# A change to a kernel

A Trainium2 kernel in Tile. Each change is traced through the code before it is run; then its result is given, and at the end why.

## The inputs

From the reference program:

~~~python
kernel_name = 'mk_seq_postln_d1_jaxref_r4_f3922a'
_drawn_inputs = setup_inputs
def setup_inputs(seed: int=0):
    np.random.seed(seed)
    _w = jnp.asarray
    def _L0_attn_setup():
        import jax, jax.numpy as jnp
        import numpy as np
        B, SEQ, EMBED, HEADS = (1, 1024, 1024, 16)
        HEAD_DIM = EMBED // HEADS
        ROT = 64
        MASKED_BIAS = -1000000000.0
        def _rotate_every_two(x):
            x1 = x[..., ::2]
            x2 = x[..., 1::2]
            return jnp.stack((-x2, x1), axis=-1).reshape(x.shape)
        def _apply_rope(x, sin, cos):
            sin = jnp.repeat(sin, 2, axis=-1)[None, :, None, :]
            cos = jnp.repeat(cos, 2, axis=-1)[None, :, None, :]
            return x * cos + _rotate_every_two(x) * sin
        key = jax.random.key(seed)
        ks = jax.random.split(key, 5)
        s = 0.02
        return {'hidden_states': jax.random.normal(ks[0], (B, SEQ, EMBED), jnp.float32), 'w_q': jax.random.normal(ks[1], (EMBED, EMBED), jnp.float32) * s, 'w_k': jax.random.normal(ks[2], (EMBED, EMBED), jnp.float32) * s, 'w_v': jax.random.normal(ks[3], (EMBED, EMBED), jnp.float32) * s, 'w_out': jax.random.normal(ks[4], (EMBED, EMBED), jnp.float32) * s}
    _L0_attn_in = _L0_attn_setup()
    def _L0_ffn_setup():
        import jax, jax.numpy as jnp
        import numpy as np
        key = jax.random.key(seed)
        k1, k2, k3 = jax.random.split(key, 3)
        B, S, D_in, D_out = (4, 512, 1024, 1024)
        x = jax.random.normal(k1, (B, S, D_in), dtype=jnp.float32)
        weight = jax.random.randint(k2, (D_out, D_in), -32, 32, dtype=jnp.int32).astype(jnp.int8)
        scales = (jax.random.uniform(k3, (D_out,), dtype=jnp.float32) * 0.002 + 0.0005).astype(jnp.float16)
        return {'x': x, 'weight': weight, 'scales': scales}
    _L0_ffn_in = _L0_ffn_setup()
    _d = {'L0_attn_hidden_states': _L0_attn_in['hidden_states'], 'L0_attn_w_q': _L0_attn_in['w_q'], 'L0_attn_w_k': _L0_attn_in['w_k'], 'L0_attn_w_v': _L0_attn_in['w_v'], 'L0_attn_w_out': _L0_attn_in['w_out'], 'L0_ffn_weight': _L0_ffn_in['weight'], 'L0_ffn_scales': _L0_ffn_in['scales']}
    _x0 = _d['L0_attn_hidden_states']
    _d['L0_attn_hidden_states'] = jax.random.normal(jax.random.fold_in(jax.random.key(seed), 1), (4, 512, 1024), dtype=_x0.dtype)
    del _x0
    return _d
def setup_inputs(seed=0):
    import zlib
    import numpy as np
    out = dict(_drawn_inputs(seed))
    spreads = {}
    factors = {}
    for name, (base, spread) in spreads.items():
        noise = np.random.default_rng([zlib.crc32(name.encode()), seed]).standard_normal(out[name].shape)
        drawn = base * np.exp(spread * noise) if base else spread * noise
        out[name] = jnp.asarray(drawn.astype(out[name].dtype))
    for name, factor in factors.items():
        out[name] = (out[name] * factor).astype(out[name].dtype)
    return out
~~~

## The kernel

This version passes the check below. Lines that stand in the diff are not repeated here, as marked.

~~~python
from contextlib import ExitStack
import concourse.bass as bass
import concourse.tile as tile
from concourse import mybir
from concourse.bass import ts
from concourse.masks import make_identity
from concourse._compat import with_exitstack
FP = mybir.dt.float32
FR = mybir.dt.float32r
HP = mybir.dt.float16
I8 = mybir.dt.int8
I32 = mybir.dt.int32
AF = mybir.ActivationFunctionType
ALU = mybir.AluOpType
AX = mybir.AxisListType
P = 128
B, S, E, H, D = 4, 512, 1024, 16, 64
NC = E // P
NHP = H // 2
NI = S // P
EPS = 1e-5
SCALE = 0.125
MASKED = -1.0e9 * SCALE
KEPT = 3.4028234e38
# ... lines 25 to 30 stand in the diff
    tc: tile.TileContext,
    xT: bass.AP,
    x: bass.AP,
    wq: bass.AP,
    wk: bass.AP,
    wv: bass.AP,
    wo: bass.AP,
    w8: bass.AP,
    scales: bass.AP,
    cos: bass.AP,
    sin: bass.AP,
    out: bass.AP,
# ... lines 43 to 235 stand in the diff
        if first == p and c == 0:
            oprod[g, p] = pool.tile([P, 512], FP, tag=tag, name=f"y_{g}_{p}")
        ps = oprod[g, first]
# ... lines 239 to 245 stand in the diff
        )
        if c < 3:
# ... lines 248 to 271 stand in the diff
            norm(xa, f"a{rows[g][0]}")
    stp = ctx.enter_context(tc.tile_pool(name="st2", bufs=4))
    def norm(r, name, stats=None):
        if stats is None:
            stats = stp.tile([P, 2, 6], FP, tag="stats", name=f"stats_{name}")
            for n in range(2):
                nc.vector.bn_stats(stats[:, n, :], r[:, ts(n, 512)])
        mv = stp.tile([P, 2], FP, tag="mv", name=f"mv_{name}")
        nc.vector.bn_aggr(mv, stats)
        rstd = stp.tile([P, 1], FP, tag="rstd", name=f"rstd_{name}")
        nc.scalar.activation(rstd, mv[:, 1:2], AF.Sqrt, bias=eps_sb)
        nc.vector.reciprocal(rstd, rstd)
        nc.vector.tensor_scalar(r, r, mv[:, 0:1], rstd, ALU.subtract, ALU.mult)
    swap = [p ^ 1 for p in range(32)]
# ... lines 286 to 397 stand in the diff
                    return
                f()
                columns -= n
        probs, prT, stats, s_ps = {}, {}, {}, {}
        def scores(u):
            nmx = st1.tile([P, 2 * NI], FP, tag="nmx", name=f"nmx_{u}")
            den = st1.tile([P, 2 * NI], FP, tag="den", name=f"den_{u}")
            rden = st1.tile([P, 2 * NI], FP, tag="rden", name=f"rden_{u}")
            stats[u] = nmx, den, rden
            t = qk.pop(u)
            for g, blocks in enumerate(GROUPS):
                ps = pdp.tile([P, 2, 512], FP, tag="d", name=f"s_{u}_{g}")
                s_ps[u, g] = ps
                for i, at in blocks:
                    n = (i + 1) * P
                    for j in range(2):
                        rows = slice(j * D, (j + 1) * D)
                        nc.tensor.matmul(
                            ps[:, j, at : at + n],
                            lhsT=t[rows, 0, ts(i, P)],
                            rhs=t[rows, 1, :n],
                            start=True,
                            stop=True,
                        )
        def maxima(u, g):
            nmx, den, rden = stats[u]
            ps = s_ps[u, g]
            for i, at in GROUPS[g]:
                diag = ps[:, :, at + i * P : at + (i + 1) * P]
                nc.vector.tensor_tensor(diag, diag, mask.unsqueeze(1).to_broadcast([P, 2, P]), ALU.min)
            for i, at in GROUPS[g]:
                n = (i + 1) * P
                nc.vector.tensor_reduce(
                    nmx[:, 2 * i : 2 * i + 2], ps[:, :, at : at + n], AX.X, ALU.max, negate=True
                )
        def softmax(u, g):
            nmx, den, rden = stats[u]
            ps = s_ps.pop((u, g))
            blocks = GROUPS[g]
            pr = prp.tile([P, 2, WIDE[g]], FP, tag=f"pr{g}", name=f"pr_{u}_{g}")
            probs[u, g] = pr
            for i, at in blocks:
                n = (i + 1) * P
                for j in range(2):
                    m = 2 * i + j
                    nc.scalar.activation(
                        pr[:, j, at : at + n],
                        ps[:, j, at : at + n],
                        AF.Exp,
                        bias=nmx[:, m : m + 1],
                        accum_out=den[:, m : m + 1],
                    )
            i0, i1 = blocks[0][0], blocks[-1][0] + 1
            nc.vector.reciprocal(rden[:, 2 * i0 : 2 * i1], den[:, 2 * i0 : 2 * i1])
            for i, at in blocks:
                n = (i + 1) * P
                for j in range(2):
                    m = 2 * i + j
                    p = pr[:, j, at : at + n]
                    nc.gpsimd.tensor_scalar(p, p, rden[:, m : m + 1], 1.0, ALU.mult, ALU.mult)
        def transposes(u, g):
            if g == 0:
                prT[u] = prTp.tile([P, 2, NB, P], FP, tag="prT", name=f"prT_{u}")
            pr = probs.pop((u, g))
            ps = pdp.tile([P, 2, 4, P], FP, tag="d", name=f"t_{u}_{g}")
            for j in range(2):
# ... lines 464 to 485 stand in the diff
                    )
            o = otp.tile([P, S], FP, tag="ot", name=f"ot_{u}")
# ... lines 488 to 535 stand in the diff
            lo = rowp.tile([P, NC, P], FR, tag="x1lo", name=f"x1lo_{t}")
            x1T[t] = hi, lo
            for n in range(2):
                ps = ps_x.tile([P, 4, P], FP, tag="xT", name=f"xT_{t}_{n}")
                for c in range(4):
                    nc.tensor.transpose(ps[:, c, :], x_sb[t][:, ts(4 * n + c, P)], ident)
# ... lines 542 to 548 stand in the diff
            stats = stp.tile([P, 2, 6], FP, tag="stats", name=f"stats_f{t}")
            for n in range(2):
                o = ts(n, 512)
                ps = ps_f.tile([P, 512], FP, tag="f", name=f"f_{t}_{n}")
                for c in range(NC):
                    for part in (hi, lo):
                        nc.tensor.matmul(
                            ps,
                            lhsT=part[:, c, :],
                            rhs=wfv[:, c, o],
                            start=(c == 0 and part is hi),
# ... lines 560 to 569 stand in the diff
                    for c in range(4):
                        out_product(g, p, c, pjp, "pj")
        with tc.manual_schedule(engines={mybir.EngineType.PE}):
            for g in range(NG):
                ta, tb = rows[g]
                if g % 2 == 0 and g // 2 + 1 < B:
                    load_ao(g // 2 + 1)
                if g:
                    ffn(rows[g - 1][0])
                    if g + 1 < NG:
                        load_x(g + 1)
                part(g + 1, (1, 6))
                transpose_x1(tb)
                part(g + 1, (2,))
                if g == NG - 1:
                    transpose_x1(ta)
                ffn(tb)
                part(g + 1, (5,))
                if g < NG - 1:
                    transpose_x1(ta)
# ... lines 590 to 596 stand in the diff
    import numpy as np
    import concourse.bacc as bacc
    from concourse.bass_utils import run_bass_kernel_spmd
    def pairs(w):
        w = np.asarray(w).reshape(NHP, P, NC, P)
        return np.ascontiguousarray(w.transpose(0, 3, 2, 1))
    def rows(w):
        w = np.asarray(w).reshape(E, NC, P)
        return np.ascontiguousarray(w.transpose(2, 1, 0))
    x = np.asarray(L0_attn_hidden_states)
    inv_freq = np.float32(1.0) / np.float32(10000.0) ** (np.arange(0, D, 2, dtype=np.float32) / np.float32(D))
    angle = (np.arange(S, dtype=np.float32)[:, None] * inv_freq[None, :]).astype(np.float32)
    angle = np.tile(np.repeat(angle.T, 2, axis=0), (2, 1))
    sign = np.where(np.arange(P) % 2 == 0, -1.0, 1.0).astype(np.float32)[:, None]
    scale = np.array([SCALE, 1.0], dtype=np.float32)[None, :, None]
    arrays = {
        "xT": np.ascontiguousarray(x.reshape(B, S, NC, P).transpose(0, 3, 2, 1)),
# ... lines 614 to 620 stand in the diff
        "cos": np.ascontiguousarray(np.cos(angle)[:, None, :] * scale),
        "sin": np.ascontiguousarray((np.sin(angle) * sign)[:, None, :] * scale),
    }
    nc = bacc.Bacc("TRN2", target_bir_lowering=False, num_devices=1)
    args = [
        nc.dram_tensor(f"in_{name}", a.shape, mybir.dt.from_np(a.dtype), kind="ExternalInput").ap()
        for name, a in arrays.items()
    ]
    args.append(nc.dram_tensor("out_0", (B * S, E), FP, kind="ExternalOutput").ap())
    with tile.TileContext(nc) as tc:
        attention_ffn_kernel(tc, *args)
    r = run_bass_kernel_spmd(nc, [{f"in_{k}": a for k, a in arrays.items()}], core_ids=[0])
    return np.asarray(r.results[0]["out_0"]).reshape(B, S, E)
~~~

## The check

Each version is built for the chip and then run in the instruction-level simulator with its race detector on. The run must end, and the outputs must be finite and agree with the reference within bounds. A version can fail by a data race, a semaphore race, a deadlock, NaN or inf, wrong values, a read of memory that it has not written, or a refusal by the build. The simulator fills memory that was never written with NaN and refuses most reads of bytes that still belong to an earlier tile. Tile gives a tile its slot at its first write; tiles of one tag take their slots in the order in which the code first writes them, while other ready work may be reordered; a deadlock over slots is found when the kernel is built.

## Change 1, to the kernel above

~~~diff
--- before.py
+++ after.py
@@ -25,6 +25,9 @@
 ORDER = (1, 6, 2, 5, 3, 7, 4)
 WEIGHT = {1: "A11", 2: "A12", 3: "S4", 4: "A22", 5: "S1", 6: "S2", 7: "S3"}
 RIGHT = {1: "B11", 2: "B21", 3: "B22", 4: "T4", 5: "T1", 6: "T2", 7: "T3"}
+X12 = 2.0**-12
+LESS = 1.0 - 2.0**-13
+NT = 3 * NC
 @with_exitstack
 def attention_ffn_kernel(
     ctx: ExitStack,
@@ -43,193 +46,80 @@
 ):
     nc = tc.nc
     PSUM = bass.MemoryType.PSUM
-    ADD, SUB = ALU.add, ALU.subtract
+    RIGHT_SIDE = "right"
+    ADD, SUB, MUL = ALU.add, ALU.subtract, ALU.mult
     const = ctx.enter_context(tc.tile_pool(name="const", bufs=1))
-    fixed = ctx.enter_context(tc.tile_pool(name="fixed", bufs=1))
     ao = [tc.dram_tile([P, NHP, S], FP, name=f"ao_{b}") for b in range(B)]
-    wqk_s = [[tc.dram_tile([P, 4, 512], FP, name=f"ws_{w}_{m}") for m in range(4)] for w in range(2)]
     wo_s = [tc.dram_tile([P, 4, 512], FP, name=f"wos_{c}") for c in range(4)]
-    r1 = fixed.tile([P, 60 * 256], FP, name="r1")
-    va_sb = [fixed.tile([P, NHP, S], FP, name=f"va_{b}") for b in range(B)]
-    def at(kb, inner):
-        return r1[:, kb * 256 : kb * 256 + 4 * inner].rearrange("p (c o) -> p c o", c=4)
     def quarter(t, k, n):
         return t[:, 4 * k : 4 * k + 4, 256 * n : 256 * n + 256]
-    def right_sums(R, early=True, late=True):
-        if early:
-            nc.vector.tensor_tensor(R["T1"], R["B12"], R["B11"], SUB)
-            nc.vector.tensor_tensor(R["T2"], R["B22"], R["T1"], SUB)
-        if late:
-            R["T3"] = R["B12"]
-            nc.vector.tensor_tensor(R["T3"], R["B22"], R["B12"], SUB)
-            nc.vector.tensor_tensor(R["T4"], R["B21"], R["T2"], SUB)
+    def right_sums(R, which=(1, 2, 3, 4)):
+        for n in which:
+            a0, a1 = (("B12", "B11"), ("B22", "T1"), ("B22", "B12"), ("B21", "T2"))[n - 1]
+            a0, a1 = R[a0], R[a1]
+            if n == 3:
+                R["T3"] = R["B12"]
+            nc.vector.tensor_tensor(R[f"T{n}"], a0, a1, SUB)
     pjp = ctx.enter_context(tc.tile_pool(name="pj", bufs=2, space=PSUM))
     pds = ExitStack()
     pdp = pds.enter_context(tc.tile_pool(name="pd", bufs=3, space=PSUM))
-    pe = ExitStack()
     ident = const.tile([P, P], FP, name="ident")
     mask = const.tile([P, P], FP, name="mask")
     cos_sb = const.tile([P, 2, S], FP, name="cos_sb")
     sin_sb = const.tile([P, 2, S], FP, name="sin_sb")
     eps_sb = const.tile([P, 1], FP, name="eps_sb")
-    with tc.tile_pool(name="xv", bufs=2) as xvp, tc.tile_pool(name="tv", bufs=1) as tvp, tc.tile_pool(
-        name="ws", bufs=1
-    ) as wsp:
-        VA = {"A11": 0, "S2": 8, "A12": 16, "S4": 24, "S1": 32, "S3": 40, "A22": 48}
-        VA = {n: at(kb, 512) for n, kb in VA.items()}
-        A21 = VA["S3"]
-        rights = {}
-        def right_v(b):
-            t = xvp.tile([P, NC, S], FP, tag="xv", name=f"xv_{b}")
-            R = {f"B{k + 1}{n + 1}": quarter(t, k, n) for k in range(2) for n in range(2)}
-            for n in (1, 2, 4):
-                R[f"T{n}"] = tvp.tile([P, 4, 256], FP, tag=f"t{n}", name=f"tv{n}_{b}")
-            rights[b] = R
-            return t, R
-        t, R = right_v(0)
-        for k, blk in ((0, "A11"), (1, "A12")):
-            for c in range(4):
-                nc.sync.dma_start(out=t[:, 4 * k + c, :256], in_=xT[0, :, 4 * k + c, :256])
-                nc.sync.dma_start(out=VA[blk][:, c, :], in_=wv[:, 4 * k + c, :512])
-        nc.sync.dma_start(out=t[:, :, 256:], in_=xT[0, :, :, 256:])
-        nc.sync.dma_start(out=VA["A22"], in_=wv[:, 4:, 512:])
-        nc.sync.dma_start(out=A21, in_=wv[:, :4, 512:])
-        right_sums(R)
-        for h in range(2):
-            h = slice(2 * h, 2 * h + 2)
-            nc.vector.tensor_tensor(VA["S1"][:, h, :], A21[:, h, :], VA["A22"][:, h, :], ADD)
-            nc.vector.tensor_tensor(VA["S2"][:, h, :], VA["S1"][:, h, :], VA["A11"][:, h, :], SUB)
-        for h in range(2):
-            h = slice(2 * h, 2 * h + 2)
-            nc.vector.tensor_tensor(VA["S3"][:, h, :], VA["A11"][:, h, :], A21[:, h, :], SUB)
-            nc.vector.tensor_tensor(VA["S4"][:, h, :], VA["A12"][:, h, :], VA["S2"][:, h, :], SUB)
-        make_identity(nc, ident)
-        nc.gpsimd.memset(mask, KEPT)
-        nc.gpsimd.affine_select(
-            out=mask,
-            in_=mask,
-            pattern=[[-1, P]],
-            compare_op=ALU.is_ge,
-            fill=MASKED,
-            base=0,
-            channel_multiplier=1,
-        )
-        nc.gpsimd.memset(eps_sb, EPS)
-        def values_of(b):
-            R = rights.pop(b)
-            va = va_sb[b]
-            def at_va(h, n):
-                return va[:, 4 * h : 4 * h + 4, 256 * n : 256 * n + 256].rearrange(
-                    "p h (i d) -> p i h d", i=2
-                )
-            tiles, sums = {}, {}
-            for p in (1, 2, 4, 6, 5, 3, 7) if b == 0 else ORDER:
-                first = {2: 1}.get(p, p)
-                if first == p:
-                    tiles[p] = pdp.tile([P, 2, 512], FP, tag="d", name=f"pv_{b}_{p}")
-                ps = tiles[first]
-                for i in range(2):
-                    for c in range(4):
-                        nc.tensor.matmul(
-                            ps[:, i, :],
-                            lhsT=R[RIGHT[p]][:, c, ts(i, P)],
-                            rhs=VA[WEIGHT[p]][:, c, :],
-                            start=(first == p and c == 0),
-                            stop=(c == 3),
-                            skip_group_check=True,
-                        )
-                ps4 = ps.rearrange("p i (h d) -> p i h d", h=4)
-                if p == 1:
-                    sums["U"] = tvp.tile([P, 2, 512], FP, tag="u", name=f"vu_{b}")
-                    nc.scalar.copy(sums["U"], ps)
-                elif p == 2:
-                    nc.scalar.copy(at_va(0, 0), ps4)
-                elif p == 6:
-                    nc.vector.tensor_add(sums["U"], ps, sums["U"])
-                elif p == 5:
-                    sums["V"] = tvp.tile([P, 2, 512], FP, tag="v", name=f"vv_{b}")
-                    nc.vector.tensor_add(sums["V"], ps, sums["U"])
-                elif p == 3:
-                    nc.vector.tensor_add(at_va(0, 1), ps4, sums["V"].rearrange("p i (h d) -> p i h d", h=4))
-                elif p == 7:
-                    W = sums["W"] = tvp.tile([P, 2, 512], FP, tag="w", name=f"vw_{b}")
-                    nc.vector.tensor_add(W, ps, sums["U"])
-                    nc.vector.tensor_add(at_va(1, 1), ps4, sums["V"].rearrange("p i (h d) -> p i h d", h=4))
-                    if b == 0:
-                        nc.vector.tensor_add(
-                            at_va(1, 0), at_va(1, 0), W.rearrange("p i (h d) -> p i h d", h=4)
-                        )
-                elif b == 0:
-                    nc.scalar.copy(at_va(1, 0), ps4)
-                else:
-                    nc.vector.tensor_add(at_va(1, 0), ps4, sums["W"].rearrange("p i (h d) -> p i h d", h=4))
-        def weight_sums(name, blocks, dst):
-            w = wsp.tile([P, 4, 512], FP, tag="w", name=f"w_{name}")
-            for n, blk in enumerate(blocks):
-                o = w[:, n, :]
-                nc.gpsimd.dma_start(out=o.rearrange("p (c o) -> p c o", o=blk.shape[-1]), in_=blk)
-            r = wsp.tile([P, 4, 512], FP, tag="s", name=f"s_{name}")
-            for n, a0, a1, op in (
-                (0, w[:, 2], w[:, 3], ADD),
-                (1, r[:, 0], w[:, 0], SUB),
-                (2, w[:, 0], w[:, 2], SUB),
-                (3, w[:, 1], r[:, 1], SUB),
-            ):
-                nc.gpsimd.tensor_tensor(r[:, n], a0, a1, op)
-            nc.gpsimd.dma_start(out=dst, in_=r)
-        with tc.manual_schedule(engines={mybir.EngineType.PE}):
-            for b in range(B):
-                if b + 1 < B:
-                    t, R = right_v(b + 1)
-                    nc.sync.dma_start(out=t, in_=xT[b + 1])
-                if b == 0:
-                    nc.sync.dma_start(out=cos_sb, in_=cos)
-                    nc.sync.dma_start(out=sin_sb, in_=sin)
-                values_of(b)
-                if b + 1 < B:
-                    right_sums(R)
-                if b < 2:
-                    for m in range(2 * b, 2 * b + 2):
-                        for k, w in enumerate((wq, wk)):
-                            blocks = [w[2 * m + a][:, 4 * e : 4 * e + 4, :] for a in range(2) for e in range(2)]
-                            weight_sums(f"{'qk'[k]}{m}", blocks, wqk_s[k][m])
-                elif b == 2:
-                    for c in range(4):
-                        blocks = [
-                            wo[:, 4 * e + c : 4 * e + c + 1, ts(a, 512)] for a in range(2) for e in range(2)
-                        ]
-                        weight_sums(f"o{c}", blocks, wo_s[c])
-    late = ctx.enter_context(tc.tile_pool(name="late", bufs=1))
-    xp = ctx.enter_context(tc.tile_pool(name="x", bufs=4))
+    warm = pjp.tile([P, 512], FP, tag="pj", name="warm")
+    nc.vector.memset(sin_sb[:, 0, :], 0.0)
+    nc.tensor.matmul(warm, lhsT=sin_sb[:, 0, :P], rhs=sin_sb[:, 0, :], start=True, stop=True)
+    make_identity(nc, ident)
+    nc.gpsimd.memset(mask, KEPT)
+    nc.gpsimd.affine_select(
+        out=mask,
+        in_=mask,
+        pattern=[[-1, P]],
+        compare_op=ALU.is_ge,
+        fill=MASKED,
+        base=0,
+        channel_multiplier=1,
+    )
+    nc.gpsimd.memset(eps_sb, EPS)
     NG = B * NI // 2
     rows = [(b * NI + i, b * NI + i + NI // 2) for b in range(B) for i in range(NI // 2)]
-    OA = {"A11": 0, "S2": 32, "A12": 40, "S1": 16, "S4": 8, "S3": 48, "A22": 24}
-    OA = {n: at(kb, 512) for n, kb in OA.items()}
-    x_sb, Bs = {}, {}
+    x_sb, Bs, O = {}, {}, {}
     lo_o, hi_o = slice(0, 512), slice(512, E)
     oprod = {}
+    def out_tiles():
+        pool = ctx.enter_context(tc.tile_pool(name="out", bufs=1, side=RIGHT_SIDE))
+        for name, kb in (
+            ("ao0", 16), ("T1", 4), ("T2", 4), ("T4", 4), ("A11", 8), ("S2", 8), ("x0", 4),
+            ("A12", 8), ("x1", 4),
+            ("S1", 8), ("u", 2), ("v", 2),
+            ("w", 2), ("sc", 2), ("words", 8),
+            ("S4", 8), ("S3", 8), ("A22", 8), ("ao1", 16), ("x2", 4), ("x3", 4),
+        ):
+            O[name] = pool.tile([P, kb * 256], FP, name=f"o_{name}")
+    def blocks(name, n):
+        return O[name].rearrange("p (c o) -> p c o", c=n)
     def load_ao(b):
-        t = va_sb[2 * (b % 2)]
+        t = blocks(f"ao{b % 2}", NC)
         for h in range(2):
             nc.sync.dma_start(out=t[:, 4 * h : 4 * h + 4, :], in_=ao[b][:, 4 * h : 4 * h + 4, :])
         R = {f"B{k + 1}{n + 1}": quarter(t, k, n) for k in range(2) for n in range(2)}
-        flat = va_sb[1].rearrange("p h s -> p (h s)")
-        for k, n in enumerate((1, 2, 4)):
-            R[f"T{n}"] = flat[:, ts(k, 1024)].rearrange("p (c s) -> p c s", c=4)
+        for n in (1, 2, 4):
+            R[f"T{n}"] = blocks(f"T{n}", 4)
         Bs[b] = R
     def load_x(g):
-        for t in rows[g]:
-            x_sb[t] = xp.tile([P, E], FP, tag="x", name=f"x_{t}")
+        for n, t in enumerate(rows[g]):
+            x_sb[t] = O[f"x{(2 * g + n) % 4}"]
             nc.sync.dma_start(out=x_sb[t], in_=x[ts(t, P), :])
-    def load_wo():
-        for p in ORDER:
-            n = WEIGHT[p]
+    def load_wo(*names):
+        for n in names:
             if n[0] == "A":
                 a, e = int(n[1]) - 1, int(n[2]) - 1
-                nc.sync.dma_start(out=OA[n], in_=wo[:, 4 * e : 4 * e + 4, ts(a, 512)])
+                nc.sync.dma_start(out=blocks(n, 4), in_=wo[:, 4 * e : 4 * e + 4, ts(a, 512)])
             else:
                 for c in range(4):
-                    nc.sync.dma_start(out=OA[n][:, c, :], in_=wo_s[c][:, int(n[1]) - 1, :])
+                    nc.sync.dma_start(out=blocks(n, 4)[:, c, :], in_=wo_s[c][:, int(n[1]) - 1, :])
     def out_product(g, p, c, pool, tag):
         b, i = divmod(g, NI // 2)
         first = {2: 1}.get(p, p)
@@ -239,7 +129,7 @@
         nc.tensor.matmul(
             ps,
             lhsT=Bs[b][RIGHT[p]][:, c, ts(i, P)],
-            rhs=OA[WEIGHT[p]][:, c, :],
+            rhs=blocks(WEIGHT[p], 4)[:, c, :],
             start=(first == p and c == 0),
             stop=(c == 3),
             skip_group_check=True,
@@ -248,24 +138,21 @@
             return
         xa, xb = (x_sb[t] for t in rows[g])
         if p == 1:
-            oprod[g, "U"] = late.tile([P, 512], FP, tag="u", name=f"u_{g}")
-            nc.scalar.copy(oprod[g, "U"], ps)
+            nc.scalar.copy(O["u"], ps)
         elif p == 2:
             nc.vector.tensor_add(xa[:, lo_o], ps, xa[:, lo_o])
         elif p == 6:
-            nc.vector.tensor_add(oprod[g, "U"], ps, oprod[g, "U"])
+            nc.vector.tensor_add(O["u"], ps, O["u"])
         elif p == 5:
-            V = late.tile([P, 512], FP, tag="v", name=f"v_{g}")
-            nc.vector.tensor_add(V, ps, oprod[g, "U"])
-            nc.gpsimd.tensor_add(xb[:, lo_o], V, xb[:, lo_o])
-            nc.gpsimd.tensor_add(xb[:, hi_o], V, xb[:, hi_o])
+            nc.vector.tensor_add(O["v"], ps, O["u"])
+            nc.gpsimd.tensor_add(xb[:, lo_o], O["v"], xb[:, lo_o])
+            nc.gpsimd.tensor_add(xb[:, hi_o], O["v"], xb[:, hi_o])
         elif p == 3:
             nc.vector.tensor_add(xb[:, lo_o], ps, xb[:, lo_o])
         elif p == 7:
-            W = late.tile([P, 512], FP, tag="w", name=f"w_{g}")
-            nc.vector.tensor_add(W, ps, oprod[g, "U"])
+            nc.vector.tensor_add(O["w"], ps, O["u"])
             nc.vector.tensor_add(xb[:, hi_o], ps, xb[:, hi_o])
-            nc.gpsimd.tensor_add(xa[:, hi_o], W, xa[:, hi_o])
+            nc.gpsimd.tensor_add(xa[:, hi_o], O["w"], xa[:, hi_o])
             norm(xb, f"a{rows[g][1]}")
         elif p == 4:
             nc.vector.tensor_add(xa[:, hi_o], ps, xa[:, hi_o])
@@ -286,112 +173,161 @@
     GROUPS = [((0, 0), (1, P)), ((2, 0),), ((3, 0),)]
     WIDE = (3 * P, 3 * P, 4 * P)
     NB = 13
-    with tc.tile_pool(name="rope", bufs=2) as ropep, tc.tile_pool(name="qk", bufs=2) as qkp, tc.tile_pool(
-        name="pr", bufs=1
-    ) as prp, tc.tile_pool(name="prT", bufs=1) as prTp, tc.tile_pool(name="st", bufs=3) as st1, tc.tile_pool(
-        name="ot", bufs=2
-    ) as otp:
-        units = [(b, hp) for b in range(B) for hp in range(NHP)]
+    with tc.tile_pool(name="raw", bufs=2) as rawp, tc.tile_pool(name="qk", bufs=2) as qkp, tc.tile_pool(
+        name="stage", bufs=3
+    ) as stagep, ExitStack() as heads, ExitStack() as at_digits:
+        digitp = at_digits.enter_context(tc.tile_pool(name="digits", bufs=1, side=RIGHT_SIDE))
+        units = [(2 * h + b, hp) for h in range(B // 2) for hp in range(NHP) for b in range(2)]
         NU = len(units)
-        NS = NU // 2
-        qk, prod, rights, weights, held = {}, {}, {}, {}, []
-        XB = {"B11": 0, "B21": 4, "B22": 12, "T1": 16, "T2": 20, "T4": 24}
-        XB = {n: at(kb, 256) for n, kb in XB.items()}
-        X3 = [at(8, 256), at(28, 256)]
-        def load_blocks(b):
-            R = rights[b] = dict(XB)
-            R["B12"] = X3[b % 2]
-            for n in ("B12", "B11", "B21", "B22"):
-                k, j = int(n[1]) - 1, int(n[2]) - 1
-                nc.sync.dma_start(out=R[n], in_=quarter(xT[b], k, j))
-        def load_su(s):
-            b, m = divmod(s, NS // B)
-            for j, p in enumerate(ORDER):
-                n = WEIGHT[p]
-                for k, w in enumerate((wq, wk)):
-                    t = at(32 + 4 * j + 2 * k, P)
-                    if n[0] == "A":
-                        a, e = int(n[1]) - 1, int(n[2]) - 1
-                        nc.sync.dma_start(out=t, in_=w[2 * m + a][:, 4 * e : 4 * e + 4, :])
-                    else:
-                        src = wqk_s[k][m][:, int(n[1]) - 1, :].rearrange("p (c o) -> p c o", c=4)
-                        nc.sync.dma_start(out=t, in_=src)
-                    weights[k, p] = t
-        def rope(u, raw):
-            rot = ropep.tile([P, 2, S], FP, tag="rot", name=f"rot_{u}", bufs=1)
+        qk, prod, va, plan = {}, {}, {}, {}
+        XD, WD = [], []
+        for b in range(2):
+            XD.append([digitp.tile([P, NC, S], FR, name=f"x_{b}_{n}") for n in "hld"])
+            for k in range(0 if b else 3):
+                WD.append([digitp.tile([P, NC, P], FR, name=f"w_{k}_{n}") for n in "hld"])
+        staged = {}
+        def later(u, slot, f):
+            plan.setdefault((u, slot), []).append(f)
+        def run(u, slot):
+            for f in plan.pop((u, slot), []):
+                f()
+        def stage(name, shape):
+            return stagep.tile(shape, FP, tag="stage", name=name)
+        def load_x2(b, n, t=None):
+            cs = slice(2 * n, 2 * n + 2)
+            if t is None:
+                t = stage(f"sx_{b}_{n}", [P, 2, S])
+                nc.sync.dma_start(out=t, in_=xT[b, :, cs, :])
+            staged[b, n] = t
+            nc.scalar.activation(XD[b % 2][0][:, cs, :], t, AF.Copy, scale=LESS)
+        def low_x(b, n):
+            h, l, d = (t[:, 2 * n : 2 * n + 2, :] for t in XD[b % 2])
+            nc.vector.tensor_tensor(l, staged.pop((b, n)), h, SUB)
+        def diff_x(b, n):
+            h, l, d = (t[:, 2 * n : 2 * n + 2, :] for t in XD[b % 2])
+            nc.vector.scalar_tensor_tensor(d, l, -1.0 / X12, h, op0=MUL, op1=ADD)
+        def load_w(k, hp, raw=None):
+            t = stage(f"sw_{k}_{hp}", [P, NC, P])
+            if raw is None:
+                nc.sync.dma_start(out=t, in_=(wq, wk, wv)[k][hp])
+                raw = t
+            nc.scalar.activation(WD[k][0], raw, AF.Copy, scale=LESS)
+            nc.scalar.activation(t, raw, AF.Copy, scale=1.0 / X12)
+            staged["w", k] = t
+        def low_w(k):
+            h, l, d = WD[k]
+            nc.vector.scalar_tensor_tensor(l, h, -1.0 / X12, staged.pop(("w", k)), op0=MUL, op1=ADD)
+        def diff_w(k):
+            h, l, d = WD[k]
+            nc.vector.tensor_tensor(d, h, l, SUB)
+        def split_w(k):
+            low_w(k)
+            diff_w(k)
+        def rope(u, k):
+            raw = prod.pop((u, k))
+            rot = rawp.tile([P, S], FP, tag="rot", name=f"rot_{u}_{k}", bufs=1)
+            if k == 0:
+                qk[u] = qkp.tile([P, 2, S], FP, tag="qk", name=f"qk_{u}")
             nc.vector.stream_shuffle(rot, raw, swap)
-            nc.gpsimd.tensor_mul(raw, raw, cos_sb)
-            nc.vector.tensor_mul(rot, rot, sin_sb)
-            t = qkp.tile([P, 2, S], FP, tag="qk", name=f"qk_{u}")
-            held.append(lambda: nc.vector.tensor_add(t, raw, rot))
-            qk[u] = t
-        def release():
-            while held:
-                held.pop(0)()
-        def qk_product(s, p, k, c):
-            b = s // (NS // B)
-            first = {2: 1}.get(p, p)
-            if first == p and k == 0 and c == 0:
-                prod[s, p] = pjp.tile([P, 2, 256], FP, tag="pj", name=f"pq_{s}_{p}")
-            ps = prod[s, first]
+            nc.vector.tensor_mul(rot, rot, sin_sb[:, k, :])
+            nc.vector.tensor_mul(raw, raw, cos_sb[:, k, :])
+            nc.vector.tensor_add(qk[u][:, k, :], raw, rot)
+        def raw_tile(u, k):
+            tag = "v" if k == 2 else "raw"
+            t = prod[u, k] = rawp.tile([P, S], FP, tag=tag, name=f"{tag}_{u}_{k}", bufs=1 if k == 2 else 2)
+            return t
+        def whole_product(u, k):
+            b, hp = units[u]
+            ps = pjp.tile([P, S], FP, tag="pj", name=f"pw_{u}_{k}")
+            for c in range(NC):
+                nc.tensor.matmul(
+                    ps, lhsT=raw_w[:, k, c, :], rhs=raw_x[:, c, :], start=(c == 0), stop=(c == NC - 1)
+                )
+            nc.scalar.copy(raw_tile(u, k), ps)
+        def product(u, k, n):
+            b, hp = units[u]
+            w, r = WD[k], XD[b % 2]
+            if n in (0, 2 * NC):
+                prod["A" if n == 0 else "D"] = pjp.tile([P, S], FP, tag="pj", name=f"p_{u}_{k}_{n}")
+            ps = prod["A" if n < 2 * NC else "D"]
+            c, part = (n // 2, n % 2) if n < 2 * NC else (n - 2 * NC, 2)
             nc.tensor.matmul(
-                ps[:, k, :],
-                lhsT=weights[k, p][:, c, :],
-                rhs=rights[b][RIGHT[p]][:, c, :],
-                start=(first == p and k == 0 and c == 0),
-                stop=(c == 3),
-                skip_group_check=True,
+                ps,
+                lhsT=w[part][:, c, :],
+                rhs=r[part][:, c, :],
+                start=n in (0, 2 * NC),
+                stop=n in (2 * NC - 1, NT - 1),
             )
-            if k == 0 or c < 3:
-                return
-            ua, ub = 2 * s, 2 * s + 1
-            half = [slice(0, 256), slice(256, 512)]
-            if p == 1:
-                prod[s, "U"] = late.tile([P, 2, 256], FP, tag="u", name=f"qu_{s}")
-                nc.scalar.copy(prod[s, "U"], ps)
-            elif p == 2:
-                prod[s, "a"] = ropep.tile([P, 2, S], FP, tag="raw", name=f"raw_{ua}")
-                nc.scalar.copy(prod[s, "a"][:, :, half[0]], ps)
-            elif p == 6:
-                nc.vector.tensor_add(prod[s, "U"], ps, prod[s, "U"])
-            elif p == 5:
-                prod[s, "V"] = late.tile([P, 2, 256], FP, tag="v", name=f"qv_{s}")
-                nc.vector.tensor_add(prod[s, "V"], ps, prod[s, "U"])
-            elif p == 3:
-                nc.vector.tensor_add(prod[s, "a"][:, :, half[1]], ps, prod[s, "V"])
-                rope(ua, prod[s, "a"])
-            elif p == 7:
-                prod[s, "b"] = ropep.tile([P, 2, S], FP, tag="raw", name=f"raw_{ub}")
-                release()
-                W = prod[s, "W"] = late.tile([P, 2, 256], FP, tag="w", name=f"qw_{s}")
-                nc.vector.tensor_add(W, ps, prod[s, "U"])
-                nc.vector.tensor_add(prod[s, "b"][:, :, half[1]], ps, prod[s, "V"])
-            elif p == 4:
-                nc.vector.tensor_add(prod[s, "b"][:, :, half[0]], ps, prod[s, "W"])
-                rope(ub, prod[s, "b"])
-                b, m = divmod(s + 1, NS // B)
-                if m == 0 and b < B:
-                    right_sums(rights[b], late=False)
+            more = u % 2 and u + 1 < NU
+            if n == 2 * NC - 1:
+                prod["tA"] = rawp.tile([P, S], FP, tag="tA", name=f"tA_{u}_{k}")
+                nc.scalar.activation(prod["tA"], ps, AF.Copy, scale=1.0 + X12)
+            if n == NT - 1:
+                nc.vector.scalar_tensor_tensor(raw_tile(u, k), ps, -X12, prod["tA"], op0=MUL, op1=ADD)
+                if k < 2:
+                    later(u - 1, "mid", lambda: rope(u, k))
+                if more:
+                    load_w(k, units[u + 1][1])
+                    at_u, slot = ((u - 1, "first"), (u - 1, "late"), (u, "early"))[k]
+                    if k == 2 and units[u + 1][0] == 2:
+                        at_u, slot = u - 1, "late"
+                    later(at_u, slot, lambda: split_w(k))
+                if k == 2 and u + 2 < NU and units[u + 2][0] != b:
+                    new_sequence(u, units[u + 2][0])
+                if (u, k) == (NU - 1, 2):
+                    at_digits.close()
+                    out_tiles()
+                    load_ao(0)
+                    load_wo("A11", "S2")
+                    load_x(0)
+                    load_wo("A12", "S1", "S4", "S3", "A22")
+                    load_x(1)
+                    right_sums(Bs[0])
+        def new_sequence(u, b):
+            load_x2(b, 0)
+            def late():
+                low_x(b, 0)
+                load_x2(b, 1)
+                load_x2(b, 2)
+                low_x(b, 1)
+                load_x2(b, 3)
+            def early():
+                low_x(b, 2)
+                low_x(b, 3)
+            later(u - 1, "late", late)
+            later(u, "early", early)
+            later(u, "first", lambda: (diff_x(b, 0), diff_x(b, 1)))
+            later(u, "late", lambda: (diff_x(b, 2), diff_x(b, 3)))
+        OUT_SUMS = (11, 17, 19, 21, 23, 25, 27, 29)
+        def out_weight_sums(n):
+            c, half = divmod(n, 2)
+            w = stage(f"so_{n}", [P, 4, 256])
+            for a in range(2):
+                for e in range(2):
+                    o = a * 512 + half * 256
+                    nc.sync.dma_start(out=w[:, 2 * a + e, :], in_=wo[:, 4 * e + c, o : o + 256])
+            def sums():
+                r = stage(f"ro_{n}", [P, 4, 256])
+                for m, a0, a1, op in (
+                    (0, w[:, 2], w[:, 3], ADD),
+                    (1, r[:, 0], w[:, 0], SUB),
+                    (2, w[:, 0], w[:, 2], SUB),
+                    (3, w[:, 1], r[:, 1], SUB),
+                ):
+                    nc.vector.tensor_tensor(r[:, m], a0, a1, op)
+                nc.sync.dma_start(out=wo_s[c][:, :, half * 256 : half * 256 + 256], in_=r)
+            return sums
         def tickets():
-            load_blocks(0)
-            right_sums(rights[0], late=False)
-            for s in range(NS):
-                yield 0, lambda s=s: load_su(s)
-                b, m = divmod(s, NS // B)
-                for p in ORDER:
-                    if m == NS // B - 1 and b + 1 < B and p == 7:
-                        yield 0, lambda b=b: load_blocks(b + 1)
-                    if m == 0 and p == 2:
-                        yield 0, lambda b=b: right_sums(rights[b], early=False)
-                    for k in range(2):
-                        for c in range(4):
-                            yield 256, lambda s=s, p=p, k=k, c=c: qk_product(s, p, k, c)
-            yield 0, load_wo
+            for u in range(1, NU):
+                for k in range(3):
+                    for n in range(NT):
+                        yield 512, lambda u=u, k=k, n=n: product(u, k, n)
             for p in ORDER:
                 for c in range(4):
-                    yield 512, lambda p=p, c=c: out_product(0, p, c, pjp, "pj")
+                    yield 2048, lambda p=p, c=c: out_product(0, p, c, pjp, "pj")
         stream = tickets()
-        def take(columns):
+        def take(n):
+            columns = n * 512
             while columns > 0:
                 n, f = next(stream, (None, None))
                 if n is None:
@@ -464,22 +400,24 @@
                 for i, at in GROUPS[g]:
                     for kb in range(at // P, at // P + i + 1):
                         nc.tensor.transpose(ps[:, j, kb, :], pr[:, j, ts(kb, P)], ident)
-            for n, (i, at) in enumerate(GROUPS[g]):
-                dst = prT[u][:, :, 3 * i : 4 * i + 1, :]
-                src = ps[:, :, at // P : at // P + i + 1, :]
-                if (g + n) % 2 == 0:
-                    nc.scalar.copy(dst, src)
-                else:
-                    nc.vector.tensor_copy(dst, src)
+            for i, at in GROUPS[g]:
+                nc.scalar.copy(prT[u][:, :, 3 * i : 4 * i + 1, :], ps[:, :, at // P : at // P + i + 1, :])
+        def turn_values(u):
+            t = prod.pop((u, 2))
+            ps = pdp.tile([P, 2, 4, P], FP, tag="d", name=f"vt_{u}")[:, 0]
+            for kb in range(NI):
+                nc.tensor.transpose(ps[:, kb, :], t[:, ts(kb, P)], ident)
+            va[u] = vap.tile([P, NI, P], FP, tag="va", name=f"va_{u}")
+            nc.scalar.copy(va[u], ps)
         def attend(u):
             b, hp = units[u]
             ps = pdp.tile([P, 2, 512], FP, tag="d", name=f"o_{u}")[:, 0, :]
-            t = prT.pop(u)
+            t, v = prT.pop(u), va.pop(u)
             for kb in range(NI):
                 for j in range(2):
                     nc.tensor.matmul(
                         ps[j * D : (j + 1) * D, kb * P :],
-                        lhsT=va_sb[b][:, hp, kb * P + j * D : kb * P + (j + 1) * D],
+                        lhsT=v[:, kb, j * D : (j + 1) * D],
                         rhs=t[:, j, 4 * kb : 3 * (NI - 1) + kb + 1 : 3, :],
                         start=(kb == 0),
                         stop=(kb == NI - 1),
@@ -488,48 +426,88 @@
             nc.scalar.copy(o, ps)
             nc.scalar.dma_start(out=ao[b][:, hp, :], in_=o)
         with tc.manual_schedule(engines={mybir.EngineType.PE, mybir.EngineType.DVE}):
-            take(56 * 256)
+            with tc.tile_pool(name="first", bufs=1) as firstp:
+                raw_w = firstp.tile([P, 3, NC, P], FP, name="raw_w")
+                raw_x = firstp.tile([P, NC, S], FP, name="raw_x")
+                nc.sync.dma_start(out=raw_w[:, 0], in_=wq[0])
+                for n in range(NC // 2):
+                    nc.sync.dma_start(out=raw_x[:, 2 * n : 2 * n + 2, :], in_=xT[0, :, 2 * n : 2 * n + 2, :])
+                    if n < 2:
+                        nc.sync.dma_start(out=raw_w[:, n + 1], in_=(wk, wv)[n][0])
+                nc.sync.dma_start(out=cos_sb, in_=cos)
+                nc.sync.dma_start(out=sin_sb, in_=sin)
+                for k in range(3):
+                    load_w(k, 0, raw_w[:, k])
+                    low_w(k)
+                for n in range(NC // 2):
+                    load_x2(0, n, raw_x[:, 2 * n : 2 * n + 2, :])
+                    low_x(0, n)
+                whole_product(0, 0)
+                for n in range(2):
+                    load_x2(1, n)
+                rope(0, 0)
+                for n in range(2):
+                    low_x(1, n)
+                    load_x2(1, n + 2)
+                    diff_x(1, n)
+                whole_product(0, 1)
+                for n in range(2, 4):
+                    low_x(1, n)
+                diff_w(0)
+                whole_product(0, 2)
+                rope(0, 1)
+                for n in range(2, 4):
+                    diff_x(1, n)
+            prp, prTp, st1, otp, vap = (
+                heads.enter_context(tc.tile_pool(name=name, bufs=bufs))
+                for name, bufs in (("pr", 1), ("prT", 1), ("st", 3), ("ot", 2), ("va", 2))
+            )
+            take(NT)
+            turn_values(0)
+            diff_w(1)
+            later(0, "early", lambda: diff_w(2))
+            later(0, "mid", lambda: (diff_x(0, 0), diff_x(0, 1)))
+            later(0, "late", lambda: (diff_x(0, 2), diff_x(0, 3)))
             for u in range(NU):
                 if u:
                     attend(u - 1)
                 scores(u)
-                if u == NU - 8:
-                    load_ao(0)
-                    load_x(0)
-                    load_x(1)
-                maxima(u, 0)
-                maxima(u, 1)
-                take(4 * 256)
-                maxima(u, 2)
-                release()
+                run(u, "early")
+                if u in OUT_SUMS:
+                    later(u, "late", out_weight_sums(OUT_SUMS.index(u)))
+                for g in range(3):
+                    maxima(u, g)
                 for g in range(3):
                     softmax(u, g)
-                if u == NU - 6:
-                    right_sums(Bs[0])
-                take(10 * 256)
+                take(26)
                 transposes(u, 0)
-                take(5 * 256)
+                run(u, "first")
+                run(u, "mid")
+                take(12)
                 transposes(u, 1)
-                take(4 * 256)
+                take(20)
+                run(u, "late")
                 transposes(u, 2)
-                take(5 * 256)
+                if u + 1 < NU:
+                    turn_values(u + 1)
+                take(14)
             attend(NU - 1)
-            take(56 * 256)
+            take(4 * 28)
     pds.close()
-    with tc.tile_pool(name="w8", bufs=1) as w8p, tc.tile_pool(name="row", bufs=2) as rowp, tc.tile_pool(
+    with tc.tile_pool(name="rf", bufs=1) as rfp, tc.tile_pool(name="w8", bufs=1) as w8p, tc.tile_pool(name="row", bufs=2) as rowp, tc.tile_pool(
         name="ps_x", bufs=2, space=PSUM
     ) as ps_x, tc.tile_pool(name="ps_f", bufs=2, space=PSUM) as ps_f:
-        words = va_sb[2].rearrange("p h s -> p (h s)")[:, : NC * E // 4]
+        words = O["words"]
         nc.sync.dma_start(out=words.bitcast(I32), in_=w8)
         w8_sb = words.bitcast(I8).rearrange("p (c o) -> p c o", c=NC)
-        sc_sb = w8p.tile([P, E], HP, name="sc_sb")
+        sc_sb = O["sc"].bitcast(HP)
         nc.sync.dma_start(out=sc_sb, in_=scales.partition_broadcast(P))
-        sc32 = r1[:, 56 * 256 : 60 * 256]
-        nc.gpsimd.tensor_copy(sc32, sc_sb)
+        sc32 = words[:, :E]
         wfv = w8p.tile([P, NC, E], FR, name="wf")
         for c in range(NC):
             nc.vector.tensor_copy(wfv[:, c, :], w8_sb[:, c, :])
-        r_flat = va_sb[3].rearrange("p h s -> p (h s)")
+        nc.gpsimd.tensor_copy(sc32, sc_sb)
+        r_flat = rfp.tile([P, 4 * E], FP, name="r_flat")
         x1T = {}
         def transpose_x1(t):
             hi = rowp.tile([P, NC, P], FR, tag="x1hi", name=f"x1hi_{t}")
@@ -542,7 +520,7 @@
                 cs = slice(4 * n, 4 * n + 4)
                 nc.scalar.copy(hi[:, cs, :], ps)
                 nc.vector.tensor_tensor(lo[:, cs, :], ps, hi[:, cs, :], ALU.subtract)
-        def ffn(t):
+        def ffn(t, last=False):
             hi, lo = x1T.pop(t)
             r = r_flat[:, ts(t % 4, E)]
             x1 = x_sb.pop(t)
@@ -560,10 +538,10 @@
                             stop=(c == NC - 1 and part is lo),
                         )
                 nc.vector.tensor_mul(r[:, o], ps, sc32[:, o])
-                nc.gpsimd.tensor_add(r[:, o], r[:, o], x1[:, o])
+                (nc.vector if last else nc.gpsimd).tensor_add(r[:, o], r[:, o], x1[:, o])
                 nc.vector.bn_stats(stats[:, n, :], r[:, o])
             norm(r, f"f{t}", stats)
-            nc.gpsimd.dma_start(out=out[ts(t, P), :], in_=r)
+            (nc.sync if last else nc.gpsimd).dma_start(out=out[ts(t, P), :], in_=r)
         def part(g, ps):
             if g < NG:
                 for p in ps:
@@ -590,7 +568,7 @@
                 part(g + 1, (3, 7, 4))
                 if g % 2 == 0 and g // 2 + 1 < B:
                     right_sums(Bs[g // 2 + 1])
-            ffn(rows[NG - 1][0])
+            ffn(rows[NG - 1][0], last=True)
 def kernel(
     L0_attn_hidden_states, L0_attn_w_q, L0_attn_w_k, L0_attn_w_v, L0_attn_w_out, L0_ffn_weight, L0_ffn_scales
 ):
@@ -614,7 +592,7 @@
         "x": np.ascontiguousarray(x.reshape(B * S, E)),
         "wq": pairs(L0_attn_w_q),
         "wk": pairs(L0_attn_w_k),
-        "wv": rows(L0_attn_w_v),
+        "wv": pairs(L0_attn_w_v),
         "wo": rows(L0_attn_w_out),
         "w8": rows(L0_ffn_weight).reshape(P, NC * E).view(np.int32),
         "scales": np.ascontiguousarray(np.asarray(L0_ffn_scales).reshape(1, E)),
~~~

### Trace

1. The hunks in order.
 - Constants X12, LESS, NT.
 - `r1`, `va_sb` and the value phase go; `ident` and `mask` stay at the top; a warm matmul, pool `out` (right side) and dict `O` arrive.
 - `out_product`, `load_ao`, `load_x` and `load_wo` move to `O` tiles.
 - q/k/v become digit products (`XD`, `WD` in float32r), with `later`/`run` plans and three `stage` slots.
 - Values are transposed per unit (`turn_values`, tag "va"); `attend` reads `v`.
 - The loop is reordered: takes 26, 12, 20, 14.
 - FFN: `rf` pool, `sc32` over `words`, `last=True`; host `wv` uses `pairs`.

2. Warm matmul. `nc.vector.memset(sin_sb[:, 0, :], 0.0)` writes all 512 columns before the matmul reads them. `warm` takes one "pj" slot and is never read. The later DMA into `sin_sb` overwrites tracked bytes. It closes.

3. Does SBUF hold during attention? Bytes per partition:
 - const 512+512+4096+4096+32 = 9248; st2 512.
 - raw: rot 2048, raw 4096, v 2048, tA 4096 = 12288; qk 8192; stage 12288.
 - digits: six X tiles of 16384 and nine W tiles of 4096 = 135168.
 - Subtotal 177696. `first` adds 12288+16384: 206368.
 - After it closes: pr 10240, prT 13312, st 288, ot 4096, va 4096, giving 209728.
 The Trainium skill's SBUF page gives about 208 KiB usable, 212992. It fits with about 3,100 spare.

4. Does `out_tiles` outgrow the closed digits? The kb list runs 16, 28 (after three T), 44, 48, 56, 60, 68, 76 (u, v, w, sc), 84, 108, 124, 132. That is 132 KiB, 135168 bytes, exactly the digits. The FFN phase: 9760 + 135168 + rf 16384 + wf 32768 + row 16384 = 210464, also under. PSUM stays 3×2 + 2 = 8 banks, and later 2+2+2.

5. The arithmetic. With e = 2^-12, w = wh + e·wl, x = xh + xl, `d` for x is xh − xl/e and for w is wh − wl. A = wh·xh + wl·xl and D = wd·xd. (1+e)A − eD gives wh·xh + wh·xl + e·wl·xh + e·wl·xl, the full product. `tA` carries (1+X12)A; the `scalar_tensor_tensor` adds −X12·D. Rounding of d enters scaled by 2^-12. Correct. Its one PSUM operand and one SBUF operand are legal for VectorE.

6. Tickets. `take(NT)` does unit 1, k=0. Iteration u consumes 72: 26 gives unit u+1 k=1 and two of k=2; 12 gives n=2..13; 20 gives n=14..23 and unit u+2 k=0 n=0..9; 14 gives n=10..23. `turn_values(u+1)` therefore follows the v write. `run(u, "mid")` follows both q and k of unit u+1, and `scores(u+1)` pops `qk` next iteration. The two raw slots are consumed by mid before the next k=0 raw at the iteration's end.

7. Are digits written before products read them? Start: `low_w` for all k, `low_x` of both sequences, `diff_x(1, ·)` and `diff_w(0)` precede `take(NT)`. `diff_w(1)` precedes take(26), and `diff_w(2)` runs in early 0. `diff_x(0, ·)` runs in mid and late 0, before unit 2's n=16, which falls in take(14). WD[0] is reloaded after product (1,0,23), when `diff_w(0)` is already done; its split in "first" 0 precedes unit 2's k=0. k=1 splits in "late" and k=2 in the next "early", each before its use.

8. The sequence change. Product (14,2,23) falls in iteration 13's take(20): the last reader of XD[0] for b=0. `load_x2(2,0)` follows; late 13 does low 0, loads 1 and 2, low 1, load 3; early 14 does low 2 and 3; first and late 14 do the diffs. Unit 16 k=0 n=0..9 comes in take(20) of iteration 14 and needs only h and l; n≥16 comes after late. Product (15,2,23) repeats this one iteration on for XD[1], and its WD[2] split is moved to late 14, which still precedes unit 16 k=2.

9. Can three stage slots lock DVE, which is in program order? End of iteration 13 holds X2, X3 and WD[0]'s stage: three. Early 14 frees two. Take(26) adds k=1; "first" frees k=0; take(20) adds k=2 and X0: three. Late 14 runs split 1, split 2, low 0, then new loads. Each load's consumer follows the consumer that frees its slot. Odd iterations with OUT_SUMS hold `so`, then `ro`, then one weight: at most three, and 13 and 15 are not in the tuple. No cycle.

10. "d" slots: `o`, three s, three t, vt in order over three slots. s tiles free through maxima and softmax, both ahead of transposes; t and vt free through ACT copies. `va` has two slots and `va_{u-1}` is read by `attend(u-1)` before `va_{u+1}`. `prT_u` comes after `attend(u-1)`. No inversion.

11. Values layout. `pairs` yields [hp, p, c, o]; the product is [o, S]; each transpose gives [s, o], so `v[:, kb, j*D : (j+1)*D]` is head j. This matches what `va_sb` supplied.

12. Hand-over. Product (31,2,23) is in iteration 30. Then digits close, `load_ao(0)` reads ao[0], finished by `attend(14)`; `wo_s` writes end in late 29, all four c, both halves. `right_sums` takes a0, a1 before rebinding T3, and T1 precedes T3. Out tickets cost 2048: 3+4 in iteration 30, 7+3+5+4 in 31, two at the end; total 28.

13. x tiles cycle modulo 4: `load_x(g+1)` reuses group g−1's after `ffn(rows[g-1][0])`. `sc32 = words[:, :E]` overwrites int8 weights, but the GpSimd copy stands after the `wfv` copies that read those bytes, so Tile orders it behind them. `sc` holds 2 KiB, 1024 fp16. The `last` path only changes engines.

14. Weighing: no fault emerged. The riskiest access is the digit overwrite at the sequence change with three stage slots, closed by `later(u, "early", early)` and the late split of WD[2]; space is tight yet totals under the limit. The forecast is a pass, the residual doubt lying in the narrow margins of space.

Verdict before the run: it passes the check (chance of passing: 80 in 100).

### Result

The version passed the check.

## Why change 1 passed

A near version deadlocked:

~~~text
DeadlockException: Deadlock detected!
Tile ro_0_3686 (needed by I-3687, InstTensorTensor from kernel.py::309) is waiting for a slot of tag 'stage' of pool 'stage' (bufs=3); all of that tag's slots are held by so_0_3541, sw_1_1_3606, sw_2_1_3671.
If the tiles on a line above must be live at the same time, raise bufs= for their tag or give some of them another tag.
  line 603, in kernel: with tile.TileContext(nc) as tc:
~~~

From that version to this one (the hunks that bear on the fault; 7 others are left out):

~~~diff
--- before.py
+++ after.py
@@ -262,19 +270,18 @@
                     load_w(k, units[u + 1][1])
                     at_u, slot = ((u - 1, "first"), (u - 1, "late"), (u, "early"))[k]
+                    if k == 2 and units[u + 1][0] == 2:
+                        at_u, slot = u - 1, "late"
                     later(at_u, slot, lambda: split_w(k))
                 if k == 2 and u + 2 < NU and units[u + 2][0] != b:
                     new_sequence(u, units[u + 2][0])
-                if (u, k) == (NU - 2, 2):
+                if (u, k) == (NU - 1, 2):
+                    at_digits.close()
+                    out_tiles()
                     load_ao(0)
                     load_wo("A11", "S2")
-                    load_x(0, (0,))
-                if (u, k) == (NU - 1, 0):
-                    load_wo("A12")
-                    load_x(0, (1,))
-                if (u, k) == (NU - 1, 1):
-                    load_wo("S1")
-                if (u, k) == (NU - 1, 2):
-                    load_wo("S4", "S3", "A22")
+                    load_x(0)
+                    load_wo("A12", "S1", "S4", "S3", "A22")
                     load_x(1)
+                    right_sums(Bs[0])
         def new_sequence(u, b):
             load_x2(b, 0)
@@ -292,4 +299,5 @@
             later(u, "first", lambda: (diff_x(b, 0), diff_x(b, 1)))
             later(u, "late", lambda: (diff_x(b, 2), diff_x(b, 3)))
+        OUT_SUMS = (11, 17, 19, 21, 23, 25, 27, 29)
         def out_weight_sums(n):
             c, half = divmod(n, 2)
@@ -465,14 +473,11 @@
                     attend(u - 1)
                 scores(u)
-                if NU // 2 <= u < NU // 2 + 8:
-                    later(u, "late", out_weight_sums(u - NU // 2))
                 run(u, "early")
+                if u in OUT_SUMS:
+                    later(u, "late", out_weight_sums(OUT_SUMS.index(u)))
                 for g in range(3):
                     maxima(u, g)
                 for g in range(3):
                     softmax(u, g)
-                if u == NU - 2:
-                    later(u, "first", lambda: right_sums(Bs[0], (1, 2)))
-                    later(u, "late", lambda: right_sums(Bs[0], (3, 4)))
                 take(26)
                 transposes(u, 0)
~~~

The risk is the three `stage` slots, because `manual_schedule` keeps DVE in code order.

In the near version `later(u, "late", out_weight_sums(u - NU // 2))` ran for `u` 16 to 23, before `run(u, "early")`. At `u` = 16 it wrote `so_0` and put `sums` first in the late list. During that iteration `product(17, 1, 23)` in `take(26)` loaded `sw_1_1`, and `product(17, 2, 23)` in `take(20)` loaded `sw_2_1`. Late 16 then began with `sums`, whose `ro_0` needed a fourth slot. `split_w(1)` comes later on DVE, and `so_0` is freed only by `sums` itself. The message names exactly these three holders.

The passing version uses `OUT_SUMS = (11, 17, 19, 21, 23, 25, 27, 29)`, all odd, and registers after `run(u, "early")`. In an odd iteration the k=1 and k=2 products belong to an even unit, so `more` is false and no weight is staged for them. The next `load_w(0, …)` falls in `take(14)`, after late. So `so` and `ro` find free slots.

The deciding rule is that a slot frees only after its tile's last access; the message names the holders.

The trace in hindsight. Step 9 decided it: it counts `so`, `ro` and one weight in odd iterations, at most three. It does not say why odd iterations are safe, namely that `more` needs an odd unit.

Step 7 is false in "k=2 in the next "early"": `units[u + 1][0] == 2` holds for every odd u from 15 to 29, so those splits run at `u - 1`, "late". Step 8 gives this for u = 15 only. Each split still precedes its use.

Recounted, the space sums (209728 and 210464 bytes) and the 28 out tickets agree. The result settles the doubt over space and slots for the build and simulator; a chip run is not run.

To carry over. When helper tiles are added to a shared tag under a fixed engine order, list at each allocation the tiles holding its slots, and, when all slots are held, check that at least one holder's last reader does not stand behind the new tile's first writer.
